# A change to a kernel

A Trainium2 kernel in raw Bass. Each change is traced through the code before it is run; then its result is given, and at the end why.

## The inputs

From the reference program:

~~~python
kernel_name = 'mk_flamingo_gated_d1_seqx_r4_a47b34'
~~~

The reference program's inputs, by name, type and shape:

~~~text
x: float32 [8, 100, 256]
ctx_1024: float32 [8, 361, 256]
g_xattn: float32 [1]
g_ffn: float32 [1]
L0_xattn_wq_w: float32 [256, 256]
L0_xattn_wk_w: float32 [256, 256]
L0_xattn_wv_w: float32 [256, 256]
L0_xattn_dense_w: float32 [256, 256]
L0_xattn_wq_b: float32 [256]
L0_xattn_wk_b: float32 [256]
L0_xattn_wv_b: float32 [256]
L0_xattn_dense_b: float32 [256]
L0_ffn_w1: float32 [1024, 256]
L0_ffn_b1: float32 [1024]
L0_ffn_w2: float32 [256, 1024]
L0_ffn_b2: float32 [256]
~~~

## The kernel

This version passes the check below.

~~~python
from contextlib import ExitStack
import numpy as np
import concourse.bass as bass
from concourse import mybir
F32 = mybir.dt.float32
BF16 = mybir.dt.bfloat16
I32 = mybir.dt.int32
ALU = mybir.AluOpType
ACT = mybir.ActivationFunctionType
AX_X = mybir.AxisListType.X
NB, LQ, D = 8, 100, 256
LK, NH, DH = 361, 16, 16
F = 1024
P = 128
CH = D // P
FCH = F // P
KEYS = [121, 120, 120]
KOFF = [0, 121, 241]
NC = len(KEYS)
G = 4
UNITS = (NH // G) * NC
KQ = LK + LQ
EPS = 1e-5
SCALE = DH ** -0.5
TWO_ONES = float(np.array([0x3F803F80], np.uint32).view(np.float32)[0])
ROUND = 1.5 * 2.0 ** 23
QMAX = 127.0
TERMS = [(0, 0), (0, 1), (0, 2), (1, 0), (1, 1), (2, 0)]
TR = len(TERMS) * DH
STACKS = sum(1 if k == q else 2 for k, q in TERMS)
MR = 2
class Batch:
    def __init__(self, pair, odd):
        self.pair, self.odd = pair, odd
        self.n = 2 * pair + odd
    def plus(self, d):
        return Batch(self.pair + (self.odd + d) // 2, (self.odd + d) % 2)
def head_of(s):
    return (s % 2) * (NH // 2) + s // 2
def build(nc, x, ctxT, wT, w1T, w2T, cols, rows, out):
    ctx = ExitStack()
    with ctx:
        def sb(name, shape, dt=F32):
            return ctx.enter_context(nc.sbuf_tensor(name, shape, dt))
        def pb(name, shape, dt=F32):
            return ctx.enter_context(nc.psum_tensor(name, shape, dt))
        def sem(name):
            return ctx.enter_context(nc.semaphore(name))
        def pair(name):
            return [sem(f"{name}{n}") for n in range(2)]
        x_sb = sb("x_sb", [LQ, NB, D])
        xb = sb("xb", [LQ, NB, D])
        x1 = sb("x1", [LQ, 2, D])
        ctx_sb = sb("ctx_sb", [P, 2, CH, LK])
        w_sb = sb("w_sb", [P, 4, CH, D])
        w1_sb = sb("w1_sb", [P, CH, F])
        w2_sb = sb("w2_sb", [P, FCH, D])
        w1q = sb("w1q", [P, CH, F], BF16)
        w2q = sb("w2q", [P, FCH, D], BF16)
        col_sb = sb("col_sb", [P, 2, CH])
        row_sb = sb("row_sb", [P, 3 * D + F + 2])
        bv = row_sb[:, 0:D]
        bd = row_sb[:, D:2 * D]
        b2 = row_sb[:, 2 * D:3 * D]
        b1 = row_sb[:, 3 * D:3 * D + F]
        gates = row_sb[:, 3 * D + F:3 * D + F + 2]
        tg = sb("tg", [P, 2])
        bdg = sb("bdg", [P, D])
        b2g = sb("b2g", [P, D])
        ident = sb("ident", [P, P])
        identb = sb("identb", [P, P], BF16)
        ones = sb("ones", [P, P])
        bst = sb("bst", [LQ, NB, 6])
        mv = sb("mv", [LQ, NB, 2])
        ve = sb("ve", [LQ, NB])
        rstd = sb("rstd", [LQ, NB])
        nt = sb("nt", [LQ, 3, NB])
        xn = sb("xn", [LQ, D])
        xnT = sb("xnT", [P, CH, LQ])
        kqf = sb("kqf", [P, CH, KQ])
        res = sb("res", [P, CH, KQ])
        parts = sb("parts", [P, 3, CH, KQ], BF16)
        stk_flat = sb("stk", [TR + MR, 2 * NH * KQ], BF16)
        stk = stk_flat[:, :].rearrange("r (o h k) -> r o h k", o=2, h=NH)
        mx = sb("mx", [LQ, NH])
        nm = sb("nm", [LQ, MR, NH], BF16)
        nmT = sb("nmT", [MR * NH, LQ], BF16)
        va = sb("va", [KEYS[0], 2, NC, NH, 32])
        pr = sb("pr", [KEYS[0], 3, G * LQ])
        raw = sb("raw", [P, NH // G, LQ])
        rden = sb("rden", [LQ, NH])
        cn = sb("cn", [LQ, D])
        cnT = sb("cnT", [P, CH, LQ])
        wsum = sb("wsum", [P, 2])
        wmean = sb("wmean", [P, 2])
        wscale = sb("wscale", [P, 2])
        wdeq = sb("wdeq", [P, 2])
        wjunk = sb("wjunk", [P, CH * F])
        wt = sb("wt", [P, 2, CH * F])
        bstf = sb("bstf", [LQ, 6])
        mvf = sb("mvf", [LQ, 2])
        big = sb("big", [LQ, 2])
        vin = sb("vin", [LQ, 2])
        rs = sb("rs", [LQ, 2])
        ntf = sb("ntf", [LQ, 2, 2])
        am = sb("am", [LQ, 2])
        inv = sb("inv", [LQ, 2])
        fq = sb("fq", [LQ, 2])
        dq = sb("dq", [LQ, 2])
        ss = sb("ss", [LQ, 1])
        xc = sb("xc", [LQ, D])
        xq = sb("xq", [LQ, D])
        q1 = sb("q1", [LQ, D], BF16)
        q1T = sb("q1T", [P, CH, LQ], BF16)
        hb = sb("hb", [LQ, F])
        hg = sb("hg", [LQ, F])
        junk = sb("junk", [LQ, F])
        hq = sb("hq", [LQ, F])
        q2 = sb("q2", [LQ, F], BF16)
        q2T = sb("q2T", [P, FCH, LQ], BF16)
        xb2 = sb("xb2", [LQ, 2, D])
        yo = sb("yo", [LQ, 2, D])
        ps_t = pb("ps_t", [P, 3, 512])
        ps_s = pb("ps_s", [P, 2, 512])
        ps_o = pb("ps_o", [P, 512])
        ps_m = [pb(f"ps_m{n}", [P, 512]) for n in range(2)]
        s_x = sem("s_x")
        s_w = sem("s_w")
        s_col = sem("s_col")
        s_row = sem("s_row")
        s_w1 = sem("s_w1")
        s_w2 = sem("s_w2")
        ctx_loaded = pair("ctx_loaded")
        consts = sem("consts")
        passed = sem("passed")
        x_stats = sem("x_stats")
        w_bounded = sem("w_bounded")
        ident_made = sem("ident_made")
        tanh_done = sem("tanh_done")
        bias_gated = sem("bias_gated")
        xb_done = sem("xb_done")
        dve = sem("dve")
        pool = sem("pool")
        act_own = sem("act_own")
        xn_ready = sem("xn_ready")
        xnT_ready = sem("xnT_ready")
        kv_done = sem("kv_done")
        kq_out = sem("kq_out")
        p0_done = sem("p0_done")
        r1_done = sem("r1_done")
        p1_done = sem("p1_done")
        p2_done = sem("p2_done")
        stacked = pair("stacked")
        max_loaded = pair("max_loaded")
        v_ready = sem("v_ready")
        s_full = sem("s_full")
        s_read = sem("s_read")
        nm_ready = sem("nm_ready")
        t_full = sem("t_full")
        exp_done = sem("exp_done")
        pv_done = sem("pv_done")
        raw_done = sem("raw_done")
        cn_ready = sem("cn_ready")
        cnT_ready = sem("cnT_ready")
        full = pair("full")
        free = pair("free")
        w_abs = sem("w_abs")
        w_sum = sem("w_sum")
        w_scaled = sem("w_scaled")
        w_ternary = sem("w_ternary")
        mean_ready = sem("mean_ready")
        factors = sem("factors")
        q1_ready = sem("q1_ready")
        g_done = sem("g_done")
        sq_done = sem("sq_done")
        hq_ready = sem("hq_ready")
        q2_ready = sem("q2_ready")
        y_ready = sem("y_ready")
        out_done = pair("out_done")
        class Step:
            def __init__(self, b, base=0, more=0):
                n = b.n if isinstance(b.n, int) else None
                self.b = b
                self.kqv = n is None or n + 2 < NB
                self.maxs = n is None or -1 <= n < NB - 1
                self.attn = n is None or 0 <= n < NB
                self.up = n is None or 0 <= n - 1 < NB
                self.down = n is None or 0 <= n - 2 < NB
                kqv, up, down, maxs, attn = self.kqv, self.up, self.down, self.maxs, self.attn
                self.names = [name for name, there in [
                    ("K0", kqv), ("K1", kqv), ("xT", kqv), ("Q", kqv), ("V01", maxs), ("mT", maxs), ("q1T", up),
                    ("rawT", attn), ("V2", maxs), ("h0", up), ("cnT", attn), ("h1", up), ("q2T", down),
                    ("dense", attn), ("y", down)] if there]
                self.base, self.more = base, more
            def bank(self, name):
                return (self.base + self.names.index(name)) % 2
            def before(self, name):
                return (self.base + self.names.index(name)) // 2 + self.more
        starts, at = {}, 0
        for b in range(-2, NB + 2):
            starts[b] = at
            at += len(Step(Batch(b // 2, b % 2)).names)
        PAIRS = range(1, NB // 2 - 1)
        PER = starts[2 * PAIRS[0] + 2] - starts[2 * PAIRS[0]]
        assert PER % 2 == 0 and all(starts[2 * p + 2] - starts[2 * p] == PER for p in PAIRS)
        def number_of(n):
            return Step(Batch(n // 2, n % 2), starts[n])
        def steps(eng, one, own=None, links=0):
            for n in range(-2, 2 * PAIRS[0]):
                one(number_of(n))
            with eng.Fori(PAIRS[0], PAIRS[-1] + 1) as i:
                if own:
                    own[1][0] = (i - PAIRS[0]) * links
                    before = own[0][0]
                for odd in range(2):
                    one(Step(Batch(i, odd), starts[2 * PAIRS[0] + odd] - PER * PAIRS[0], PER // 2 * i))
                assert not own or own[0][0] - before == links, own[0][0] - before
            if own:
                own[1][0] = links * (len(PAIRS) - 1)
            for n in range(2 * (PAIRS[-1] + 1), NB + 2):
                one(number_of(n))
        def wait(eng, s, value):
            if not (isinstance(value, int) and value <= 0):
                eng.wait_ge(s, value)
        def take(eng, st, name):
            wait(eng, free[st.bank(name)], st.before(name))
            return ps_m[st.bank(name)]
        def given(eng, st, name):
            eng.wait_ge(full[st.bank(name)], st.before(name) + 1)
            return ps_m[st.bank(name)]
        block = ctx.enter_context(nc.Block())
        @block.sync
        def _(sp):
            sp.dma_start(w_sb[:, :, :, :], wT).then_inc(s_w, 16)
            sp.dma_start(ctx_sb[:, 0], ctxT[0]).then_inc(ctx_loaded[0], 16)
            sp.dma_start(x_sb[:, :, :], x.rearrange("b q d -> q b d")).then_inc(s_x, 16)
            sp.dma_start(col_sb[:, :, :], cols).then_inc(s_col, 16)
            sp.dma_start(row_sb[:, :], rows.partition_broadcast(P)).then_inc(s_row, 16)
            sp.dma_start(ctx_sb[:, 1], ctxT[1]).then_inc(ctx_loaded[1], 16)
            sp.dma_start(w1_sb[:, :, :], w1T).then_inc(s_w1, 16)
            sp.dma_start(w2_sb[:, :, :], w2T).then_inc(s_w2, 16)
            def stack(b, part, count):
                sp.wait_ge((p0_done, p1_done, p2_done)[part], count)
                for t, (kp, qp) in enumerate(TERMS):
                    to = stk[t * DH:(t + 1) * DH, b.odd]
                    if kp == qp == part:
                        sp.dma_start(to, parts[:, part, :, :]).then_inc(stacked[b.odd], 16)
                    elif kp == part:
                        sp.dma_start(to[:, :, 0:LK], parts[:, part, :, 0:LK]).then_inc(stacked[b.odd], 16)
                    elif qp == part:
                        sp.dma_start(to[:, :, LK:KQ], parts[:, part, :, LK:KQ]).then_inc(stacked[b.odd], 16)
            def maxima(b, st):
                sp.wait_ge(free[st.bank("mT")], st.before("mT") + 1)
                sp.dma_start(stk[TR:TR + MR, b.odd, :, LK:KQ], nmT[:, :]).then_inc(max_loaded[b.odd], 16)
            def step(st):
                b = st.b
                made = b.n + 3
                if st.kqv:
                    if not (isinstance(b.n, int) and b.n < 0):
                        sp.wait_ge(t_full, UNITS * (b.n + 1))
                        sp.sem_inc(passed, 1)
                    stack(b.plus(2), 0, made)
                if st.maxs:
                    maxima(b.plus(1), st)
                if st.kqv:
                    stack(b.plus(2), 1, made)
                    stack(b.plus(2), 2, made)
                if st.down:
                    sp.wait_ge(y_ready, b.n - 1)
                    sp.dma_start(out[bass.ds(b.n - 2, 1)].rearrange("o q d -> (o q) d"), yo[:, b.odd]
                                 ).then_inc(out_done[b.odd], 16)
            steps(sp, step)
            for odd in range(2):
                sp.wait_ge(out_done[odd], 16 * (NB // 2))
        @block.gpsimd
        def _(gp):
            n, turns = [0], [0]
            def reach(s, value):
                gp.wait_ge(s, value)
                if not isinstance(value, int):
                    gp.sem_inc(passed, 1)
            def link(ins):
                n[0] += 1
                ins.then_inc(pool, 1)
                reach(pool, n[0] + turns[0])
            link(nc.gpsimd.memset(ident[:, :], 0.0))
            link(nc.gpsimd.affine_select(out=ident[:, :], in_=ident[:, :], compare_op=ALU.not_equal, fill=1.0,
                                         base=0, pattern=[[-1, P]], channel_multiplier=1))
            nc.gpsimd.tensor_copy(identb[:, :], ident[:, :]).then_inc(ident_made, 1)
            nc.gpsimd.memset(ones[:, :], 1.0).then_inc(ident_made, 1)
            gp.wait_ge(ident_made, 2)
            nc.gpsimd.memset(stk_flat[TR:TR + MR, :].bitcast(F32), TWO_ONES).then_inc(consts, 1)
            gp.wait_ge(consts, 1)
            nc.gpsimd.memset(va[:, :, :, :, DH:32], 1.0).then_inc(consts, 1)
            gp.wait_ge(consts, 2)
            def residue(b, part):
                if part == 1:
                    gp.wait_ge(p0_done, b.n + 1)
                    nc.gpsimd.tensor_tensor(res[:, :, :], kqf[:, :, :], parts[:, 0], ALU.subtract).then_inc(r1_done, 1)
                else:
                    gp.wait_ge(p1_done, b.n + 1)
                    nc.gpsimd.tensor_tensor(parts[:, 2], res[:, :, :], parts[:, 1], ALU.subtract).then_inc(p2_done, 1)
            def ternary(k, w, wq, n, last):
                if not last:
                    gp.wait_ge(w_scaled, 1)
                    nc.gpsimd.tensor_scalar(wt[:, k], w, wscale[:, k:k + 1], ROUND, ALU.mult, ALU.add).then_inc(w_ternary, 1)
                else:
                    gp.wait_ge(w_bounded, k + 1)
                    nc.gpsimd.tensor_scalar(wq, wt[:, k], 1.0, -ROUND, ALU.mult, ALU.add).then_inc(w_ternary, 1)
            def up(b):
                reach(mean_ready, b.n + 1)
                link(nc.gpsimd.tensor_tensor(xb2[:, b.odd], x1[:, b.odd], b2g[0:LQ, :], ALU.add))
                reach(factors, b.n + 1)
                link(nc.gpsimd.tensor_scalar(xq[:, :], xc[:, :], fq[:, 0:1], ROUND, ALU.mult, ALU.add))
                nc.gpsimd.tensor_scalar(q1[:, :], xq[:, :], 1.0, -ROUND, ALU.mult, ALU.add).then_inc(q1_ready, 1)
            def down(b):
                reach(hq_ready, b.n + 1)
                nc.gpsimd.tensor_scalar(q2[:, :], hq[:, :], 1.0, -ROUND, ALU.mult, ALU.add).then_inc(q2_ready, 1)
            def step(st):
                b = st.b
                if st.kqv:
                    residue(b.plus(2), 1)
                    residue(b.plus(2), 2)
                if st.up:
                    up(b.plus(-1))
                if st.down:
                    down(b.plus(-2))
                if isinstance(b.n, int) and b.n == -1:
                    gp.wait_ge(bias_gated, 1)
                    nc.gpsimd.tensor_tensor(xb[:, :, :], x_sb[:, :, :], bdg[0:LQ, None, :].to_broadcast([LQ, NB, D]),
                                            ALU.add).then_inc(xb_done, 1)
                if isinstance(b.n, int) and b.n in (-1, 0):
                    for k, w, wq in ((0, w1_sb, w1q), (1, w2_sb, w2q)):
                        ternary(k, w[:, :, :].rearrange("p c f -> p (c f)"), wq[:, :, :].rearrange("p c f -> p (c f)"),
                                CH * F, b.n == 0)
            steps(gp, step, (n, turns), links=2 * 2)
        @block.scalar
        def _(act):
            act.sem_inc(exp_done, 3)
            act.sem_inc(raw_done, 1)
            act.wait_ge(s_row, 16)
            nc.scalar.activation(tg[:, :], gates, ACT.Tanh).then_inc(tanh_done, 1)
            def k_evict(b, st, c):
                ps = given(act, st, f"K{c}")
                if c == 0:
                    wait(act, r1_done, b.n)
                nc.scalar.activation(kqf[:, c, 0:LK], ps[:, 0:LK], ACT.Identity,
                                     bias=col_sb[:, 0, c:c + 1]).then_inc(free[st.bank(f"K{c}")], 1)
            def q_evict(b, st):
                ps = given(act, st, "Q")
                nc.scalar.activation(kqf[:, 0, LK:KQ], ps[:, 0:LQ], ACT.Identity, bias=col_sb[:, 1, 0:1])
                nc.scalar.activation(kqf[:, 1, LK:KQ], ps[:, LQ:2 * LQ], ACT.Identity,
                                     bias=col_sb[:, 1, 1:2]).then_inc(free[st.bank("Q")], 1)
            def xT_evict(b, st):
                ps = given(act, st, "xT")
                nc.scalar.activation(xnT[:, :, :], ps[:, 0:CH * LQ].rearrange("p (c q) -> p c q", c=CH),
                                     ACT.Copy).then_inc(free[st.bank("xT")], 1)
            def exps(b, u):
                c = u % NC
                act.wait_ge(t_full, UNITS * b.n + u + 1)
                act.wait_ge(pv_done, UNITS * b.n + u + 1)
                nc.scalar.activation(pr[0:KEYS[c], u % 3, :], ps_t[0:KEYS[c], u % 3, 0:G * LQ], ACT.Exp,
                                     scale=SCALE).then_inc(exp_done, 1)
            def magnitudes(k, w, n):
                wait(act, w_abs, k)
                nc.scalar.activation(wjunk[:, 0:n], w, ACT.Abs, accum_out=wsum[:, k:k + 1]).then_inc(w_abs, 1)
            def q1T_evict(st):
                ps = given(act, st, "q1T").bitcast(BF16)
                nc.scalar.activation(q1T[:, :, :], ps[:, 0:CH * LQ].rearrange("p (c q) -> p c q", c=CH),
                                     ACT.Copy).then_inc(free[st.bank("q1T")], 1)
            def gelu(b, st):
                act.wait_ge(free[st.bank("h0")], st.before("h0") + 1)
                act.wait_ge(free[st.bank("h1")], st.before("h1") + 1)
                nc.scalar.activation(hg[:, :], hb[:, :], ACT.Gelu).then_inc(g_done, 1)
                act.wait_ge(g_done, b.n + 1)
                nc.scalar.activation(junk[:, :], hg[:, :], ACT.Square, accum_out=ss[:, :]).then_inc(sq_done, 1)
            def to_steps(b):
                act.wait_ge(factors, b.n + 2)
                nc.scalar.activation(hq[:, :], hg[:, :], ACT.Copy, scale=fq[:, 1:2], bias=ROUND).then_inc(hq_ready, 1)
            def q2T_evict(st):
                ps = given(act, st, "q2T").bitcast(BF16)
                nc.scalar.activation(q2T[:, :, :], ps[:, 0:FCH * LQ].rearrange("p (c q) -> p c q", c=FCH),
                                     ACT.Copy).then_inc(free[st.bank("q2T")], 1)
            def step(st):
                b = st.b
                for u in range(UNITS):
                    if st.attn:
                        exps(b, u)
                    if st.attn and st.kqv and u == 0:
                        act.dma_start(ctx_sb[:, b.odd], ctxT[bass.ds(b.n + 2, 1)].rearrange("o p c k -> p (o c) k")
                                      ).then_inc(ctx_loaded[b.odd], 16)
                    if st.kqv and u in (4, 5):
                        k_evict(b.plus(2), st, u - 4)
                    if st.kqv and u == 5:
                        xT_evict(b.plus(2), st)
                    if st.kqv and u == 6:
                        q_evict(b.plus(2), st)
                if st.attn:
                    act.wait_ge(pv_done, 3 + UNITS * (b.n + 1))
                    nc.scalar.activation(raw[:, :, :], ps_o[:, 0:NH // G * LQ].rearrange("p (g q) -> p g q", q=LQ),
                                         ACT.Copy).then_inc(raw_done, 1)
                if st.up:
                    q1T_evict(st)
                if st.down:
                    to_steps(b.plus(-2))
                if st.attn:
                    ps = given(act, st, "cnT")
                    nc.scalar.activation(cnT[:, :, :], ps[:, 0:CH * LQ].rearrange("p (c q) -> p c q", c=CH),
                                         ACT.Copy).then_inc(free[st.bank("cnT")], 1)
                if st.down:
                    q2T_evict(st)
                if st.up:
                    gelu(b.plus(-1), st)
                if isinstance(b.n, int) and b.n == -1:
                    act.wait_ge(s_w1, 16)
                    magnitudes(0, w1_sb[:, :, :].rearrange("p c f -> p (c f)"), CH * F)
                    act.wait_ge(s_w2, 16)
                    magnitudes(1, w2_sb[:, :, :].rearrange("p c f -> p (c f)"), FCH * D)
            act.wait_ge(s_col, 16)
            steps(act, step)
        @block.vector
        def _(dv):
            n = [0]
            turns = [0]
            def link(ins, between=None):
                n[0] += 1
                ins.then_inc(dve, 1)
                if between:
                    between()
                dv.wait_ge(dve, n[0] + turns[0])
            V = nc.vector
            def rsqrt(y, v, t0, t1, between=None):
                link(V.tensor_scalar(t0.bitcast(I32), v.bitcast(I32), 1, None, ALU.logical_shift_right), between)
                link(V.tensor_scalar(y.bitcast(I32), t0.bitcast(I32), -1, 0x5F3759DF, ALU.mult, ALU.add), between)
                for _ in range(3):
                    link(V.scalar_tensor_tensor(out=t0, in0=y, scalar=-0.5, in1=v, op0=ALU.mult, op1=ALU.mult), between)
                    link(V.tensor_tensor(t1, t0, y, ALU.mult), between)
                    link(V.scalar_tensor_tensor(out=y, in0=t1, scalar=1.5, in1=y, op0=ALU.add, op1=ALU.mult), between)
            dv.wait_ge(s_x, 16)
            for b in range(NB):
                V.bn_stats(bst[:, b, :], x_sb[:, b, :]).then_inc(x_stats, 1)
            for b in range(NB):
                dv.wait_ge(x_stats, b + 1)
                last = V.bn_aggr(mv[:, b, :], bst[:, b, :])
            link(last)
            link(V.tensor_scalar(ve[:, :], mv[:, :, 1], EPS, None, ALU.add))
            rsqrt(rstd[:, :], ve[:, :], nt[:, 0, :], nt[:, 1, :])
            P0_AT, P1_AT = 9, 15
            def norm(b):
                at_ = bass.ds(b.n, 1)
                V.tensor_scalar(xn[:, :], x_sb[:, at_, :].rearrange("q o d -> q (o d)"),
                                mv[:, at_, 0], rstd[:, at_], ALU.subtract, ALU.mult).then_inc(xn_ready, 1)
            def maxes(b, lo, hi):
                for s in range(lo, hi):
                    dv.wait_ge(s_full, NH * b.n + s + 1)
                    V.reduce_max(mx[:, s:s + 1], ps_s[0:LQ, s % 2, 0:LK], AX_X).then_inc(s_read, 1)
            def minus_max(b):
                dv.wait_ge(s_read, NH * (b.n + 1))
                link(V.tensor_scalar(nm[:, 0, :], mx[:, :], -1.0, None, ALU.mult))
                V.scalar_tensor_tensor(out=nm[:, 1, :], in0=mx[:, :], scalar=-1.0, in1=nm[:, 0, :],
                                       op0=ALU.mult, op1=ALU.subtract).then_inc(nm_ready, 1)
            def mT_evict(b, st):
                ps = given(dv, st, "mT")
                before = b.plus(-1)
                if not (isinstance(b.n, int) and b.n == 0):
                    dv.wait_ge(max_loaded[before.odd], 16 * (before.pair + 1))
                V.tensor_copy(nmT[:, :], ps.bitcast(BF16)[0:MR * NH, 0:LQ]).then_inc(free[st.bank("mT")], 1)
            def part0(b, st):
                dv.wait_ge(free[st.bank("Q")], st.before("Q") + 1)
                dv.wait_ge(free[1 - st.bank("Q")], st.before("K1") + 1)
                before = b.plus(-1)
                if not (isinstance(b.n, int) and b.n == 0):
                    dv.wait_ge(stacked[before.odd], 16 * STACKS * (before.pair + 1))
                V.tensor_copy(parts[:, 0], kqf[:, :, :]).then_inc(p0_done, 1)
            def part1(b):
                dv.wait_ge(r1_done, b.n + 1)
                V.tensor_copy(parts[:, 1], res[:, :, :]).then_inc(p1_done, 1)
            def values(b, st, name):
                ps = given(dv, st, name)
                chunks = (0, 1) if name == "V01" else (2,)
                if not isinstance(b.n, int) or b.n >= 2:
                    dv.wait_ge(pv_done, 3 + UNITS * (b.n - 1))
                for c in chunks:
                    last = V.tensor_tensor(
                        va[0:KEYS[c], b.odd, c, :, 0:DH],
                        ps[0:KEYS[c], (c % 2) * D:(c % 2) * D + D].rearrange("k (h d) -> k h d", d=DH),
                        bv[0:KEYS[c], :].rearrange("k (h d) -> k h d", d=DH), ALU.add)
                last.then_inc(free[st.bank(name)], 1)
            def normalize(b, st):
                ps = given(dv, st, "rawT")[0:LQ, :].rearrange("q (s e) -> q s e", e=32)
                link(V.reciprocal(rden[:, :], ps[:, :, DH]))
                V.tensor_tensor(cn[:, :].rearrange("q (s d) -> q s d", d=DH), ps[:, :, 0:DH],
                                rden[:, :, None].to_broadcast([LQ, NH, DH]), ALU.mult).then_inc(free[st.bank("rawT")], 1)
            def residual(b, st):
                ps = given(dv, st, "dense")
                V.scalar_tensor_tensor(out=x1[:, b.odd], in0=ps[0:LQ, 0:D], scalar=tg[0:LQ, 0:1],
                                       in1=xb[:, bass.ds(b.n, 1), :].rearrange("q o d -> q (o d)"),
                                       op0=ALU.mult, op1=ALU.add).then_inc(free[st.bank("dense")], 1)
                dv.wait_ge(free[st.bank("dense")], st.before("dense") + 1)
            def up_stats(b, between):
                V.bn_stats(bstf[:, :], x1[:, b.odd]).then_inc(dve, 1)
                n[0] += 1
                between()
                dv.wait_ge(dve, n[0] + turns[0])
                dv.sem_inc(passed, 1)
                V.bn_aggr(mvf[:, :], bstf[:, :]).then_inc(mean_ready, 1)
                between()
                dv.wait_ge(mean_ready, b.n + 1)
                link(V.tensor_scalar(xc[:, :], x1[:, b.odd], mvf[:, 0:1], None, ALU.subtract), between)
                V.reduce_max(big[:, 0:1], xc[:, :], AX_X, apply_absolute_value=True)
                link(V.tensor_scalar(vin[:, 0:1], mvf[:, 1:2], 1.0 + EPS, EPS * EPS, ALU.mult, ALU.add), between)
            def down_stats(b, between):
                dv.wait_ge(sq_done, b.n + 1)
                V.reduce_max(big[:, 1:2], hg[:, :], AX_X, apply_absolute_value=True)
                link(V.tensor_scalar(vin[:, 1:2], ss[:, :], 1.0 / F, EPS, ALU.mult, ALU.add), between)
            def scales(up, down, between):
                o = slice(0 if up else 1, 2 if down else 1)
                rsqrt(rs[:, o], vin[:, o], ntf[:, 0, o], ntf[:, 1, o], between)
                link(V.tensor_tensor(am[:, o], big[:, o], rs[:, o], ALU.mult), between)
                link(V.tensor_scalar(am[:, o], am[:, o], 1e-5, None, ALU.max), between)
                link(V.reciprocal(inv[:, o], am[:, o]), between)
                V.scalar_tensor_tensor(out=dq[:, o], in0=am[:, o], scalar=1.0 / QMAX, in1=wdeq[0:LQ, o],
                                       op0=ALU.mult, op1=ALU.mult)
                V.scalar_tensor_tensor(out=fq[:, o], in0=inv[:, o], scalar=QMAX, in1=rs[:, o],
                                       op0=ALU.mult, op1=ALU.mult).then_inc(factors, 1)
            def hidden(st, half):
                ps = given(dv, st, f"h{half}")
                at_ = slice(half * (F // 2), (half + 1) * (F // 2))
                V.scalar_tensor_tensor(out=hb[:, at_], in0=ps[0:LQ, :], scalar=dq[:, 0:1], in1=b1[0:LQ, at_],
                                       op0=ALU.mult, op1=ALU.add).then_inc(free[st.bank(f"h{half}")], 1)
            def result(b, st):
                ps = given(dv, st, "y")
                if not isinstance(b.n, int) or b.n >= 2:
                    dv.wait_ge(out_done[b.odd], 16 * b.pair)
                V.scalar_tensor_tensor(out=yo[:, b.odd], in0=ps[0:LQ, 0:D], scalar=dq[:, 1:2], in1=xb2[:, b.odd],
                                       op0=ALU.mult, op1=ALU.add).then_inc(free[st.bank("y")], 1)
                dv.wait_ge(free[st.bank("y")], st.before("y") + 1)
                dv.sem_inc(y_ready, 1)
            def step(st):
                b, place = st.b, [0]
                def between():
                    at_ = place[0]
                    place[0] += 1
                    if at_ == P0_AT:
                        if st.kqv:
                            part0(b.plus(2), st)
                    elif at_ == P1_AT:
                        if st.kqv:
                            part1(b.plus(2))
                    elif st.maxs and at_ < NH + 2:
                        s = at_ - (at_ > P0_AT) - (at_ > P1_AT)
                        maxes(b.plus(1), s, s + 1)
                if st.kqv:
                    norm(b.plus(2))
                if st.down:
                    down_stats(b.plus(-2), between)
                if st.up:
                    up_stats(b.plus(-1), between)
                if st.up or st.down:
                    scales(st.up, st.down, between)
                while place[0] < NH + 2:
                    between()
                if st.maxs:
                    minus_max(b.plus(1))
                    values(b.plus(1), st, "V01")
                    mT_evict(b.plus(1), st)
                if st.attn:
                    normalize(b, st)
                if st.maxs:
                    values(b.plus(1), st, "V2")
                if st.up:
                    hidden(st, 0)
                    hidden(st, 1)
                if st.attn:
                    residual(b, st)
                if st.down:
                    result(b.plus(-2), st)
                if isinstance(b.n, int) and b.n == 0:
                    for k in range(2):
                        dv.wait_ge(w_ternary, k + 1)
                        V.tensor_scalar(wt[:, k], wt[:, k], ROUND + 1.0, ROUND - 1.0, ALU.min, ALU.max).then_inc(w_bounded, 1)
                if isinstance(b.n, int) and b.n == -2:
                    dv.wait_ge(s_row, 16)
                    dv.wait_ge(tanh_done, 1)
                    V.tensor_scalar(bdg[:, :], bd, tg[:, 0:1], None, ALU.mult).then_inc(bias_gated, 1)
                    V.tensor_scalar(b2g[:, :], b2, tg[:, 1:2], None, ALU.mult).then_inc(bias_gated, 1)
                if isinstance(b.n, int) and b.n == -1:
                    dv.wait_ge(w_sum, 1)
                    link(V.tensor_scalar(wmean[:, :], ps_o[:, 0:2], 1.0 / (F * D), 1e-5, ALU.mult, ALU.max))
                    link(V.tensor_copy(wdeq[:, 0:1], wmean[:, 0:1]))
                    link(V.tensor_tensor(wdeq[:, 1:2], wmean[:, 1:2], tg[:, 1:2], ALU.mult))
                    V.reciprocal(wscale[:, :], wmean[:, :]).then_inc(w_scaled, 1)
                    dv.wait_ge(xb_done, 1)
            dv.wait_ge(s_row, 16)
            dv.wait_ge(consts, 2)
            steps(dv, step, (n, turns), links=2 * 20)
        @block.tensor
        def _(pe):
            MM = nc.tensor.matmul
            pe.sem_inc(pv_done, 3)
            def xT(b, st):
                ps = take(pe, st, "xT")
                pe.wait_ge(xn_ready, b.n + 1)
                for c in range(CH):
                    last = nc.tensor.transpose(ps[:, c * LQ:(c + 1) * LQ], xn[:, c * P:(c + 1) * P], ident[0:LQ, 0:LQ])
                last.then_inc(full[st.bank("xT")], 1)
            def keys(b, st, half):
                ps = take(pe, st, f"K{half}")
                if half == 0:
                    pe.wait_ge(ctx_loaded[b.odd], 16 * (b.pair + 1))
                for c in range(CH):
                    last = MM(ps[:, 0:LK], w_sb[:, 1, c, half * P:(half + 1) * P], ctx_sb[:, b.odd, c, :],
                              start=(c == 0), stop=(c == CH - 1))
                last.then_inc(full[st.bank(f"K{half}")], 1)
            def queries(b, st):
                ps = take(pe, st, "Q")
                pe.wait_ge(free[st.bank("xT")], st.before("xT") + 1)
                for half in range(CH):
                    for c in range(CH):
                        last = MM(ps[:, half * LQ:(half + 1) * LQ], w_sb[:, 0, c, half * P:(half + 1) * P],
                                  xnT[:, c, :], start=(c == 0), stop=(c == CH - 1))
                last.then_inc(full[st.bank("Q")], 1)
            def values(b, st, name):
                ps = take(pe, st, name)
                for k in ((0, 1) if name == "V01" else (2,)):
                    at_ = (k % 2) * D
                    for c in range(CH):
                        last = MM(ps[0:KEYS[k], at_:at_ + D], ctx_sb[:, b.odd, c, KOFF[k]:KOFF[k] + KEYS[k]],
                                  w_sb[:, 2, c, :], start=(c == 0), stop=(c == CH - 1))
                last.then_inc(full[st.bank(name)], 1)
            def scores_q(b, lo, hi):
                for s in range(lo, hi):
                    if s == 0:
                        pe.wait_ge(stacked[b.odd], 16 * STACKS * (b.pair + 1))
                    wait(pe, s_read, NH * b.n + s - 1)
                    MM(ps_s[0:LQ, s % 2, 0:LK], stk[0:TR, b.odd, s, LK:KQ], stk[0:TR, b.odd, s, 0:LK],
                       start=True, stop=True).then_inc(s_full, 1)
            def mT(b, st):
                ps = take(pe, st, "mT")
                pe.wait_ge(nm_ready, b.n + 1)
                nc.tensor.transpose(ps.bitcast(BF16)[0:MR * NH, 0:LQ], nm[:, :, :].rearrange("q m s -> q (m s)"),
                                    identb[0:LQ, 0:LQ]).then_inc(full[st.bank("mT")], 1)
            def scores_k(b, u):
                g, c = u // NC, u % NC
                if u == 0:
                    pe.wait_ge(max_loaded[b.odd], 16 * (b.pair + 1))
                pe.wait_ge(exp_done, UNITS * b.n + u + 1)
                for j in range(G):
                    s = g * G + j
                    last = MM(ps_t[0:KEYS[c], u % 3, j * LQ:(j + 1) * LQ],
                              stk[:, b.odd, s, KOFF[c]:KOFF[c] + KEYS[c]], stk[:, b.odd, s, LK:KQ],
                              start=True, stop=True)
                last.then_inc(t_full, 1)
            def mix(b, u):
                g, c = u // NC, u % NC
                if u == 0:
                    pe.wait_ge(raw_done, b.n + 1)
                    if isinstance(b.n, int) and b.n == 0:
                        pe.wait_ge(w_scaled, 1)
                pe.wait_ge(exp_done, 3 + UNITS * b.n + u + 1)
                for j in range(G):
                    last = MM(ps_o[32 * j:32 * j + 32, g * LQ:(g + 1) * LQ], va[0:KEYS[c], b.odd, c, g * G + j, :],
                              pr[0:KEYS[c], u % 3, j * LQ:(j + 1) * LQ], start=(c == 0), stop=(c == NC - 1))
                last.then_inc(pv_done, 1)
            def rawT(b, st):
                ps = take(pe, st, "rawT")
                pe.wait_ge(raw_done, b.n + 2)
                for g in range(NH // G):
                    last = nc.tensor.transpose(ps[0:LQ, g * P:(g + 1) * P], raw[:, g, :], ident[:, :])
                last.then_inc(full[st.bank("rawT")], 1)
            def cnT_(b, st):
                ps = take(pe, st, "cnT")
                pe.wait_ge(free[st.bank("rawT")], st.before("rawT") + 1)
                for c in range(CH):
                    last = nc.tensor.transpose(ps[:, c * LQ:(c + 1) * LQ], cn[:, c * P:(c + 1) * P], ident[0:LQ, 0:LQ])
                last.then_inc(full[st.bank("cnT")], 1)
            def dense(b, st):
                ps = take(pe, st, "dense")
                pe.wait_ge(free[st.bank("cnT")], st.before("cnT") + 1)
                for c in range(CH):
                    last = MM(ps[0:LQ, 0:D], cnT[:, c, :], w_sb[:, 3, c, :], start=(c == 0), stop=(c == CH - 1))
                last.then_inc(full[st.bank("dense")], 1)
            def up_T(b, st):
                ps = take(pe, st, "q1T").bitcast(BF16)
                pe.wait_ge(q1_ready, b.n + 1)
                for c in range(CH):
                    last = nc.tensor.transpose(ps[:, c * LQ:(c + 1) * LQ], q1[:, c * P:(c + 1) * P], identb[0:LQ, 0:LQ])
                last.then_inc(full[st.bank("q1T")], 1)
            def up_mm(b, st, half):
                ps = take(pe, st, f"h{half}")
                if half == 0:
                    pe.wait_ge(free[st.bank("q1T")], st.before("q1T") + 1)
                    if isinstance(b.n, int) and b.n == 0:
                        pe.wait_ge(w_ternary, 4)
                for c in range(CH):
                    last = MM(ps[0:LQ, :], q1T[:, c, :], w1q[:, c, half * (F // 2):(half + 1) * (F // 2)],
                              start=(c == 0), stop=(c == CH - 1))
                last.then_inc(full[st.bank(f"h{half}")], 1)
            def down_T(b, st):
                ps = take(pe, st, "q2T").bitcast(BF16)
                pe.wait_ge(q2_ready, b.n + 1)
                for c in range(FCH):
                    last = nc.tensor.transpose(ps[:, c * LQ:(c + 1) * LQ], q2[:, c * P:(c + 1) * P], identb[0:LQ, 0:LQ])
                last.then_inc(full[st.bank("q2T")], 1)
            def down_mm(st):
                ps = take(pe, st, "y")
                pe.wait_ge(free[st.bank("q2T")], st.before("q2T") + 1)
                for c in range(FCH):
                    last = MM(ps[0:LQ, 0:D], q2T[:, c, :], w2q[:, c, :], start=(c == 0), stop=(c == FCH - 1))
                last.then_inc(full[st.bank("y")], 1)
            HEADS_BY = [0, 0, 1, 2, 4, 5, 7, 8, 10, 11, 13, 14, 16]
            def step(st):
                b = st.b
                for u in range(UNITS):
                    if st.attn:
                        scores_k(b, u)
                    if st.kqv and u in (4, 5):
                        keys(b.plus(2), st, u - 4)
                    if st.kqv and u == 5:
                        xT(b.plus(2), st)
                    if st.kqv and u == 6:
                        queries(b.plus(2), st)
                    if st.maxs:
                        scores_q(b.plus(1), HEADS_BY[u], HEADS_BY[u + 1])
                    if st.attn and u > 0:
                        mix(b, u - 1)
                if st.attn:
                    mix(b, UNITS - 1)
                if st.maxs:
                    values(b.plus(1), st, "V01")
                    mT(b.plus(1), st)
                if st.up:
                    up_T(b.plus(-1), st)
                if st.attn:
                    rawT(b, st)
                if st.maxs:
                    values(b.plus(1), st, "V2")
                if st.up:
                    up_mm(b.plus(-1), st, 0)
                if st.attn:
                    cnT_(b, st)
                if st.up:
                    up_mm(b.plus(-1), st, 1)
                if st.down:
                    down_T(b.plus(-2), st)
                if st.attn:
                    dense(b, st)
                if st.down:
                    down_mm(st)
                if isinstance(b.n, int) and b.n == -1:
                    pe.wait_ge(w_abs, 2)
                    MM(ps_o[:, 0:2], ones[:, :], wsum[:, :], start=True, stop=True).then_inc(w_sum, 1)
            pe.wait_ge(ident_made, 2)
            pe.wait_ge(s_w, 16)
            pe.wait_ge(consts, 2)
            steps(pe, step)
IN = ["x", "ctxT", "wT", "w1T", "w2T", "cols", "rows"]
def kernel(x, ctx_1024, g_xattn, g_ffn, L0_xattn_wq_w, L0_xattn_wk_w, L0_xattn_wv_w, L0_xattn_dense_w,
           L0_xattn_wq_b, L0_xattn_wk_b, L0_xattn_wv_b, L0_xattn_dense_b,
           L0_ffn_w1, L0_ffn_b1, L0_ffn_w2, L0_ffn_b2):
    import concourse.bacc as bacc
    from concourse.bass_utils import run_bass_kernel_spmd
    a = {k: np.asarray(v) for k, v in locals().items() if isinstance(v, (np.ndarray,)) or hasattr(v, "shape")}
    kq = np.array([[(c * (NH // 2) + p % 8) * DH + p // 8 for p in range(P)] for c in range(CH)]).ravel()
    sd = np.array([head_of(s) * DH + d for s in range(NH) for d in range(DH)])
    def columns(w):
        return w.T.reshape(w.shape[1] // P, P, w.shape[0]).transpose(1, 0, 2)
    arrays = {
        "x": a["x"],
        "ctxT": a["ctx_1024"].transpose(0, 2, 1).reshape(NB, CH, P, LK).transpose(0, 2, 1, 3),
        "wT": np.stack([columns(a["L0_xattn_wq_w"][kq]), columns(a["L0_xattn_wk_w"][kq]),
                        columns(a["L0_xattn_wv_w"][sd]), columns(a["L0_xattn_dense_w"][:, sd])], axis=1),
        "w1T": columns(a["L0_ffn_w1"]),
        "w2T": columns(a["L0_ffn_w2"]),
        "cols": np.stack([a["L0_xattn_wk_b"][kq].reshape(CH, P).T, a["L0_xattn_wq_b"][kq].reshape(CH, P).T], axis=1),
        "rows": np.concatenate([a["L0_xattn_wv_b"][sd], a["L0_xattn_dense_b"], a["L0_ffn_b2"], a["L0_ffn_b1"],
                                a["g_xattn"], a["g_ffn"]]),
    }
    arrays = {k: np.ascontiguousarray(v) for k, v in arrays.items()}
    nc = bacc.Bacc("TRN2", target_bir_lowering=False, num_devices=1)
    ins = [nc.dram_tensor(k, arrays[k].shape, mybir.dt.from_np(arrays[k].dtype), kind="ExternalInput").ap() for k in IN]
    out = nc.dram_tensor("out", (NB, LQ, D), F32, kind="ExternalOutput").ap()
    build(nc, *ins, out)
    r = run_bass_kernel_spmd(nc, [arrays], core_ids=[0])
    return r.results[0]["out"]
~~~

## The check

Each version is built for the chip and then run in the instruction-level simulator with its race detector on. The run must end, and the outputs must be finite and agree with the reference within bounds. A version can fail by a data race, a semaphore race, a deadlock, NaN or inf, wrong values, a read of memory that it has not written, or a refusal by the build. The simulator fills memory that was never written with NaN and refuses most reads of bytes that still belong to an earlier tile.

## Change 1, to the kernel above

~~~diff
--- before.py
+++ after.py
@@ -177,6 +177,8 @@
         q2_ready = sem("q2_ready")
         y_ready = sem("y_ready")
         out_done = pair("out_done")
+        K0_AT, XT_AT, K1_AT, Q_AT = 1, 2, 3, 4
+        P0_AT, P1_AT, STEPS_AT, Q1T_AT = 5, 8, 9, 10
         class Step:
             def __init__(self, b, base=0, more=0):
                 n = b.n if isinstance(b.n, int) else None
@@ -188,8 +190,8 @@
                 self.down = n is None or 0 <= n - 2 < NB
                 kqv, up, down, maxs, attn = self.kqv, self.up, self.down, self.maxs, self.attn
                 self.names = [name for name, there in [
-                    ("K0", kqv), ("K1", kqv), ("xT", kqv), ("Q", kqv), ("V01", maxs), ("mT", maxs), ("q1T", up),
-                    ("rawT", attn), ("V2", maxs), ("h0", up), ("cnT", attn), ("h1", up), ("q2T", down),
+                    ("K0", kqv), ("xT", kqv), ("K1", kqv), ("Q", kqv), ("q1T", up), ("h0", up), ("h1", up),
+                    ("mT", maxs), ("rawT", attn), ("V01", maxs), ("cnT", attn), ("q2T", down), ("V2", maxs),
                     ("dense", attn), ("y", down)] if there]
                 self.base, self.more = base, more
             def bank(self, name):
@@ -355,6 +357,16 @@
                 ps = given(act, st, "xT")
                 nc.scalar.activation(xnT[:, :, :], ps[:, 0:CH * LQ].rearrange("p (c q) -> p c q", c=CH),
                                      ACT.Copy).then_inc(free[st.bank("xT")], 1)
+            def part0(b, st):
+                act.wait_ge(free[st.bank("Q")], st.before("Q") + 1)
+                act.wait_ge(free[st.bank("K1")], st.before("K1") + 1)
+                before = b.plus(-1)
+                if not (isinstance(b.n, int) and b.n == 0):
+                    act.wait_ge(stacked[before.odd], 16 * STACKS * (before.pair + 1))
+                nc.scalar.activation(parts[:, 0], kqf[:, :, :], ACT.Copy).then_inc(p0_done, 1)
+            def part1(b):
+                act.wait_ge(r1_done, b.n + 1)
+                nc.scalar.activation(parts[:, 1], res[:, :, :], ACT.Copy).then_inc(p1_done, 1)
             def exps(b, u):
                 c = u % NC
                 act.wait_ge(t_full, UNITS * b.n + u + 1)
@@ -372,6 +384,7 @@
                 act.wait_ge(free[st.bank("h0")], st.before("h0") + 1)
                 act.wait_ge(free[st.bank("h1")], st.before("h1") + 1)
                 nc.scalar.activation(hg[:, :], hb[:, :], ACT.Gelu).then_inc(g_done, 1)
+            def squares(b):
                 act.wait_ge(g_done, b.n + 1)
                 nc.scalar.activation(junk[:, :], hg[:, :], ACT.Square, accum_out=ss[:, :]).then_inc(sq_done, 1)
             def to_steps(b):
@@ -389,20 +402,26 @@
                     if st.attn and st.kqv and u == 0:
                         act.dma_start(ctx_sb[:, b.odd], ctxT[bass.ds(b.n + 2, 1)].rearrange("o p c k -> p (o c) k")
                                       ).then_inc(ctx_loaded[b.odd], 16)
-                    if st.kqv and u in (4, 5):
-                        k_evict(b.plus(2), st, u - 4)
-                    if st.kqv and u == 5:
+                    if st.kqv and u in (K0_AT, K1_AT):
+                        k_evict(b.plus(2), st, (K0_AT, K1_AT).index(u))
+                    if st.kqv and u == XT_AT:
                         xT_evict(b.plus(2), st)
-                    if st.kqv and u == 6:
+                    if st.kqv and u == Q_AT:
                         q_evict(b.plus(2), st)
+                    if st.kqv and u == P0_AT:
+                        part0(b.plus(2), st)
+                    if st.kqv and u == P1_AT:
+                        part1(b.plus(2))
+                    if st.down and u == STEPS_AT:
+                        to_steps(b.plus(-2))
+                    if st.up and u == Q1T_AT:
+                        q1T_evict(st)
                 if st.attn:
                     act.wait_ge(pv_done, 3 + UNITS * (b.n + 1))
                     nc.scalar.activation(raw[:, :, :], ps_o[:, 0:NH // G * LQ].rearrange("p (g q) -> p g q", q=LQ),
                                          ACT.Copy).then_inc(raw_done, 1)
                 if st.up:
-                    q1T_evict(st)
-                if st.down:
-                    to_steps(b.plus(-2))
+                    gelu(b.plus(-1), st)
                 if st.attn:
                     ps = given(act, st, "cnT")
                     nc.scalar.activation(cnT[:, :, :], ps[:, 0:CH * LQ].rearrange("p (c q) -> p c q", c=CH),
@@ -410,7 +429,7 @@
                 if st.down:
                     q2T_evict(st)
                 if st.up:
-                    gelu(b.plus(-1), st)
+                    squares(b.plus(-1))
                 if isinstance(b.n, int) and b.n == -1:
                     act.wait_ge(s_w1, 16)
                     magnitudes(0, w1_sb[:, :, :].rearrange("p c f -> p (c f)"), CH * F)
@@ -445,7 +464,6 @@
             link(last)
             link(V.tensor_scalar(ve[:, :], mv[:, :, 1], EPS, None, ALU.add))
             rsqrt(rstd[:, :], ve[:, :], nt[:, 0, :], nt[:, 1, :])
-            P0_AT, P1_AT = 9, 15
             def norm(b):
                 at_ = bass.ds(b.n, 1)
                 V.tensor_scalar(xn[:, :], x_sb[:, at_, :].rearrange("q o d -> q (o d)"),
@@ -465,16 +483,6 @@
                 if not (isinstance(b.n, int) and b.n == 0):
                     dv.wait_ge(max_loaded[before.odd], 16 * (before.pair + 1))
                 V.tensor_copy(nmT[:, :], ps.bitcast(BF16)[0:MR * NH, 0:LQ]).then_inc(free[st.bank("mT")], 1)
-            def part0(b, st):
-                dv.wait_ge(free[st.bank("Q")], st.before("Q") + 1)
-                dv.wait_ge(free[1 - st.bank("Q")], st.before("K1") + 1)
-                before = b.plus(-1)
-                if not (isinstance(b.n, int) and b.n == 0):
-                    dv.wait_ge(stacked[before.odd], 16 * STACKS * (before.pair + 1))
-                V.tensor_copy(parts[:, 0], kqf[:, :, :]).then_inc(p0_done, 1)
-            def part1(b):
-                dv.wait_ge(r1_done, b.n + 1)
-                V.tensor_copy(parts[:, 1], res[:, :, :]).then_inc(p1_done, 1)
             def values(b, st, name):
                 ps = given(dv, st, name)
                 chunks = (0, 1) if name == "V01" else (2,)
@@ -538,18 +546,12 @@
                 dv.sem_inc(y_ready, 1)
             def step(st):
                 b, place = st.b, [0]
+                quiet = 6 if st.up else 0
                 def between():
-                    at_ = place[0]
+                    at_ = place[0] - quiet
                     place[0] += 1
-                    if at_ == P0_AT:
-                        if st.kqv:
-                            part0(b.plus(2), st)
-                    elif at_ == P1_AT:
-                        if st.kqv:
-                            part1(b.plus(2))
-                    elif st.maxs and at_ < NH + 2:
-                        s = at_ - (at_ > P0_AT) - (at_ > P1_AT)
-                        maxes(b.plus(1), s, s + 1)
+                    if st.maxs and 0 <= at_ < NH:
+                        maxes(b.plus(1), at_, at_ + 1)
                 if st.kqv:
                     norm(b.plus(2))
                 if st.down:
@@ -558,19 +560,20 @@
                     up_stats(b.plus(-1), between)
                 if st.up or st.down:
                     scales(st.up, st.down, between)
-                while place[0] < NH + 2:
+                while place[0] - quiet < NH:
                     between()
                 if st.maxs:
                     minus_max(b.plus(1))
-                    values(b.plus(1), st, "V01")
+                if st.up:
+                    hidden(st, 0)
+                    hidden(st, 1)
+                if st.maxs:
                     mT_evict(b.plus(1), st)
                 if st.attn:
                     normalize(b, st)
                 if st.maxs:
+                    values(b.plus(1), st, "V01")
                     values(b.plus(1), st, "V2")
-                if st.up:
-                    hidden(st, 0)
-                    hidden(st, 1)
                 if st.attn:
                     residual(b, st)
                 if st.down:
@@ -708,41 +711,41 @@
                 for c in range(FCH):
                     last = MM(ps[0:LQ, 0:D], q2T[:, c, :], w2q[:, c, :], start=(c == 0), stop=(c == FCH - 1))
                 last.then_inc(full[st.bank("y")], 1)
-            HEADS_BY = [0, 0, 1, 2, 4, 5, 7, 8, 10, 11, 13, 14, 16]
+            HEADS_BY = [0, 0, 0, 1, 2, 4, 6, 8, 9, 11, 13, 14, 16]
             def step(st):
                 b = st.b
                 for u in range(UNITS):
                     if st.attn:
                         scores_k(b, u)
-                    if st.kqv and u in (4, 5):
-                        keys(b.plus(2), st, u - 4)
-                    if st.kqv and u == 5:
+                    if st.kqv and u in (K0_AT, K1_AT):
+                        keys(b.plus(2), st, (K0_AT, K1_AT).index(u))
+                    if st.kqv and u == XT_AT:
                         xT(b.plus(2), st)
-                    if st.kqv and u == 6:
+                    if st.kqv and u == Q_AT:
                         queries(b.plus(2), st)
                     if st.maxs:
                         scores_q(b.plus(1), HEADS_BY[u], HEADS_BY[u + 1])
                     if st.attn and u > 0:
                         mix(b, u - 1)
+                    if st.up and u == Q1T_AT:
+                        up_T(b.plus(-1), st)
                 if st.attn:
                     mix(b, UNITS - 1)
+                if st.up:
+                    up_mm(b.plus(-1), st, 0)
+                    up_mm(b.plus(-1), st, 1)
                 if st.maxs:
-                    values(b.plus(1), st, "V01")
                     mT(b.plus(1), st)
-                if st.up:
-                    up_T(b.plus(-1), st)
                 if st.attn:
                     rawT(b, st)
                 if st.maxs:
-                    values(b.plus(1), st, "V2")
-                if st.up:
-                    up_mm(b.plus(-1), st, 0)
+                    values(b.plus(1), st, "V01")
                 if st.attn:
                     cnT_(b, st)
-                if st.up:
-                    up_mm(b.plus(-1), st, 1)
                 if st.down:
                     down_T(b.plus(-2), st)
+                if st.maxs:
+                    values(b.plus(1), st, "V2")
                 if st.attn:
                     dense(b, st)
                 if st.down:
~~~

### Trace

1. The hunks, in order.
 - Shared constants: `K0_AT, XT_AT, K1_AT, Q_AT = 1, 2, 3, 4` and `P0_AT, P1_AT, STEPS_AT, Q1T_AT = 5, 8, 9, 10`.
 - `names`: a new order over the two `ps_m` banks, touching `full` and `free`.
 - Scalar: gains `part0` and `part1` (`kqf`, `res`, `parts`, `p0_done`, `p1_done`, `stacked`). `squares` is split from `gelu`. The evictions move, `to_steps` goes to u=9, `q1T_evict` to u=10, and `gelu` before `cnT`.
 - Vector: loses `part0`/`part1`. `between` now only runs `maxes`, after 6 quiet places. `hidden` moves ahead of `mT_evict`, and V01 goes after `normalize`.
 - Tensor: new `HEADS_BY`, new places for K0/xT/K1/Q/q1T, and a new tail order.

2. Bank order. Does Tensor take the banks in `names` order? Tensor issues K0 (u=1), xT (2), K1 (3), Q (4), q1T (10), then h0, h1, mT, rawT, V01, cnT, q2T, V2, dense, y. The list has exactly this order. There are still 15 names in a full step, so PER = 30, which is even. K0 and K1 are at indices 0 and 2 and share a bank; Q at index 3 has the other. In step -2 the list is K0, xT, K1, Q at base 0: K0 bank 0 before 0, xT bank 1 before 0, K1 bank 0 before 1, Q bank 1 before 1. The counts agree.

3. `part0` on Scalar reads `kqf`, written by the same engine. It waits `free[st.bank("K1")]` at before+1 and `free[st.bank("Q")]` at before+1. K0's increment is on the same semaphore as K1's and is lower, so all evictions are covered. Overwriting `parts[:, 0]` needs the old DMAs finished, which is `stacked[before.odd]`, and GpSimd's old read finished, which `wait(act, r1_done, b.n)` in `k_evict` gives. `part1` waits `r1_done` at b.n+1; the old reads of `parts[:, 1]` are behind `p2_done` and then `stacked`. GpSimd rewrites `res` only after it waited on `p1_done`. A Copy from F32 SBUF to BF16 SBUF is legal on ScalarE. This closes.

4. Does the scale chain deadlock against `up_T` at u=10? In a middle step with up and down, the `between` calls before `factors` are 1 (down_stats) + 4 (up_stats) + 11 (rsqrt) + 3 = 19. With quiet = 6, `at_` ends at 12, so heads 0..12 must be read first. Tensor has issued heads up to `HEADS_BY[10]` = 13, exclusive, by the end of u=9. That includes head 12. At u=10 head 13 waits for 12 reads, which are given before `factors`. Scalar waits for `factors` at u=9 after `exps(9)`; Tensor's u=9 heads need nothing from later exps (`mix(8)` needs `exps(8)`). GpSimd reaches `up` after `p1_done`, which Scalar gives at u=8. There is no cycle here.

5. `gelu` earlier: is `hg` overwritten while still read? Vector's `reduce_max` of `hg` in `down_stats` precedes `hidden`, whose `free[h0]`/`free[h1]` increments `gelu` waits for. `to_steps` reads `hg` on Scalar before `q1T_evict`, whose `free` increment `up_mm` waits for; `hidden` waits for `up_mm`, so `gelu`'s waits cover that read too. `hb` is rewritten by `hidden` only after `down_stats` waited `sq_done`, which follows `g_done`. `dq` reaches `hidden` through `factors`, `q1_ready` and `full`. This closes.

6. The waits that left Vector with `part0`. The removed `dv.wait_ge(free[st.bank("Q")], st.before("Q") + 1)` placed Vector behind `queries`, which come after `xT` on Tensor. What does Vector write that depended on it? `norm` writes the single buffer `xn` and has no wait of its own: `V.tensor_scalar(xn[:, :], ...).then_inc(xn_ready, 1)`. The reader is Tensor's `xT`, `nc.tensor.transpose(..., xn[:, c * P:(c + 1) * P], ...)`. Something must order `norm` of batch k+1 after `xT` of batch k.

7. Middle step b=3: `norm(5)` must follow `xT(4)`, issued in step 2 at u=2. In step 2 Vector waits on `s_full` for later heads and on `full` for mT and V01. Tensor issued all of those after `xT`. MATMULs complete in program order, as the Trainium skill's TensorE page states, so the order holds there. From step -1 to step 0 it is the same, since `maxs` is true at n = -1.

8. First boundary, step -2 to step -1. At n = -2: kqv is true (0 < 8); maxs is false (`-1 <= n` fails); attn, up and down are false. Vector runs `norm(0)` and `xn_ready` goes to 1. `quiet` is 0, and the loop calls `between` 16 times; each does nothing, because `if st.maxs and ...` is false. No `values`, `mT_evict` or `normalize` runs. The n == -2 tail waits `s_row` ≥ 16 (a DMA) and `tanh_done` ≥ 1 (Scalar's first activation, before any of its steps), then issues `bdg` and `b2g`. Step -1 then starts with `norm(1)`, which overwrites `xn`.

9. Could an earlier wait order Tensor's `xT(0)` before that write? Before its steps Vector waited `s_x`, its own `dve`/`x_stats`, `s_row` and `consts` ≥ 2 (GpSimd). None comes from Tensor, and none follows `xT(0)`, which itself waits `xn_ready` ≥ 1, so it can only run after `norm(0)`. Tensor reaches `xT(0)` after `s_w`, `ctx_loaded[0]` and the K0 matmuls. `norm(1)` on Vector needs none of these. The read of `xn` by `xT(0)` and the write by `norm(1)` are therefore unordered. In the passing code `between` at place 9 ran `part0` in step -2 whatever `maxs` was, so the wait on `free[Q]` stood in this gap.

10. Other places. SP's `maxima` still waits for mT's eviction. `ctx_sb[:, b.odd]` is reloaded after `exps(b, 0)` waited a `t_full` that Tensor raises after V2 of the previous step. `va` keeps its `pv_done` wait. No second fault appears.

11. Weighing: one fault, certain on every schedule because no semaphore path exists. It is a write-after-read on `xn` at the second `norm`. If the write landed early, batch 0's queries would also be wrong, but the race detector meets the unordered pair first. The forecast is a data race near the start of the run.

Verdict before the run: it fails with a data race (chance of passing: 4 in 100).

### Result

The version failed with a data race.

~~~text
RaceCondition: Single-core race (core 0)
WRITE(xn) without proper synchronization with prior op WRITE(xn) which is DVE instruction #29, but this WRITE is only synchronized with DVE instructions through #28.
Prior Instruction I-956 : DVE TensorScalarPtr wait:S[consts]>=2 out=[dt.float32@xn_set:[[256, 100], [1, 256]]] in=[dt.float32@x_sb_set:[[2048, 100], [1, 256]], dt.float32@mv_set:[[16, 100], [2, 1]], dt.float32@rstd_set:[[8, 100], [1, 1]]] op0=AluOpType.subtract reverse0=False op1=AluOpType.mult reverse1=False apply_transpose=False is_tensor_scalar_addr=False is_scalar_tensor_tensor=False is_tensor_tensor_scan=False negate_second_output=False  update:S[xn_ready]++1
Current Instruction I-961 : DVE TensorScalarPtr out=[dt.float32@xn_set:[[256, 100], [1, 256]]] in=[dt.float32@x_sb_set+256:[[2048, 100], [1, 256]], dt.float32@mv_set+2:[[16, 100], [2, 1]], dt.float32@rstd_set+1:[[8, 100], [1, 1]]] op0=AluOpType.subtract reverse0=False op1=AluOpType.mult reverse1=False apply_transpose=False is_tensor_scalar_addr=False is_scalar_tensor_tensor=False is_tensor_tensor_scan=False negate_second_output=False  update:S[xn_ready]++1
~~~

## Trying a fix

Step 9 found this. The message's I-956 and I-961 are `norm(0)` and `norm(1)`: the second write of `xn` needs DVE instruction #29, but Vector is synchronized only through #28. A wait for `xT(0)` in the n == -2 tail is missing; later steps hold it.

~~~diff
--- before.py
+++ after.py
@@ -584,4 +584,5 @@
                         V.tensor_scalar(wt[:, k], wt[:, k], ROUND + 1.0, ROUND - 1.0, ALU.min, ALU.max).then_inc(w_bounded, 1)
                 if isinstance(b.n, int) and b.n == -2:
+                    dv.wait_ge(full[st.bank("xT")], st.before("xT") + 1)
                     dv.wait_ge(s_row, 16)
                     dv.wait_ge(tanh_done, 1)
~~~

In step -2 `xT` has bank 1 and count 0, so Vector waits for `full[1]` at 1. Tensor raises it after the transposes, which waited for `xn_ready`; both the first write and its reads then precede `norm(1)`. The next increment, for Q, follows on Tensor. K0, `xT` and their evictions need nothing later from Vector, so no cycle arises. The remaining risk is a fault elsewhere in the large reorder that this early race hid. Chance of passing: 85 in 100.

The patched version passed the check.

The run confirms the wait as the cure, with no deadlock and no further fault reported; the patched version was not run on a chip. The order is needed for `norm(1)` only, yet the wait stands ahead of `bdg` and `b2g`, so their overlap with `xT(0)` is given up. At the end of the same tail it would keep that overlap. Scalar keeps `part0` and `part1`. The hunks of change 1 were run only together, and they passed with the added wait; no hunk was run alone.

## Why change 1 failed

The message shows that the race detector asks for a semaphore path between the two writes of `xn`, although both are on Vector. It does not ask this of every pair on one engine: the accumulating matmuls of `keys` write the same PSUM bytes with no wait between them, and they pass. Before the change, `part0` at place 9 of `between` gave that path in step -2 through its wait for the Q eviction, which follows `queries` and so `xT(0)`. The Trainium skill's overview calls unsynchronized access by parallel engines a real hazard, so a chip could give batch 0 wrong queries, depending on timing.

The trace in hindsight. The forecast was right. Steps 6, 8 and 9 decided it. Step 11 named "a write-after-read on `xn`"; the message reports two writes, left unordered by the same missing wait. Recounted in step 4: 1 + 4 + 11 + 3 = 19 calls, last `at_` 12, `HEADS_BY[10]` = 13. The patched version adds one wait in step -2, so its pass bears out the closures of steps 3, 4, 5 and 10 in the simulator, and step 7 as well, because no later `norm` got a wait.

To carry over. When a block with waits moves to another engine, list every later read and write on its old engine that has no wait of its own, and check the partial steps at both ends, where conditional work that would supply another path may be absent.
